# Query projection moved to a split float32r product, with high and low parts of Wq and of the normalised input

A Trainium2 kernel in raw Bass, reviewed for correctness before it was run.

## The reference

~~~python
import numpy as np
import jax
import jax.numpy as jnp
def _softmax(x, axis=-1):
    return jax.nn.softmax(x, axis=axis)
def _gelu(x):
    return jax.nn.gelu(x, approximate=True)
def _silu(x):
    return jax.nn.silu(x)
def _sigmoid(x):
    return jax.nn.sigmoid(x)
def _layernorm(x, axis=-1, eps=1e-05):
    m = jnp.mean(x, axis=axis, keepdims=True)
    v = jnp.var(x, axis=axis, keepdims=True)
    return (x - m) / jnp.sqrt(v + eps)
def _scatter_add(tgt, idx, src, axis=0):
    return tgt.at[idx].add(src)
def _segment_sum(src, seg, n):
    return jax.ops.segment_sum(src, seg, n)
kernel_name = 'mk_flamingo_gated_d1_seqx_r4_84b567'
def setup_inputs(seed: int=0):
    np.random.seed(seed)
    _w = jnp.asarray
    def _rec_inputs():
        import jax
        import jax.numpy as jnp
        _rk = jax.random.key(seed)
        x = 7.22e-05 + 1 * jax.random.normal(jax.random.fold_in(_rk, 1), (32, 256, 256), jnp.float32)
        _lenS = 256 - jax.random.randint(jax.random.fold_in(_rk, 7), (32,), 0, max(1, 256 // 4) + 1, jnp.int32)
        _lenS2 = 77 - jax.random.randint(jax.random.fold_in(_rk, 8), (32,), 0, max(1, 77 // 4) + 1, jnp.int32)
        _ctx_1024P = jax.random.normal(jax.random.fold_in(_rk, 11), (32, 16, 256), jnp.float32)
        _ctx_1024c = jax.random.dirichlet(jax.random.fold_in(_rk, 511), 0.3 * jnp.ones((16,), jnp.float32), (32, 77))
        _ctx_1024t = jnp.einsum('bsk,bkd->bsd', _ctx_1024c, _ctx_1024P)
        _ctx_1024t = _ctx_1024t * jax.lax.rsqrt(jnp.mean(jnp.square(_ctx_1024t)) + 1e-12) * 0.953939
        ctx_1024 = 4.13588e-05 + 0.999923 * (_ctx_1024t + 0.3 * jax.random.normal(jax.random.fold_in(_rk, 611), (32, 77, 256), jnp.float32))
        _validS = jnp.arange(256)[None, :] < _lenS[:, None]
        _validS2 = jnp.arange(77)[None, :] < _lenS2[:, None]
        _causal = jnp.tril(jnp.ones((256, 256), dtype=bool))
        mask_BxS2_ik0 = jnp.where(jnp.broadcast_to(_validS2[:, :], (32, 77)), 0, 1).astype(jnp.int32)
        _g = jax.random.normal(jax.random.fold_in(_rk, 9001), (2, 1), jnp.float32)
        _g = jnp.sign(_g) * jnp.maximum(jnp.abs(_g), 1.0) + (_g == 0) * 1.0
        g_xattn = _g[0]
        g_ffn = _g[1]
        return (x, ctx_1024, mask_BxS2_ik0, g_xattn, g_ffn)
    x, ctx_1024, mask_BxS2_ik0, g_xattn, g_ffn = _rec_inputs()
    def _L0_xattn_setup():
        import jax, jax.numpy as jnp
        import numpy as np
        HID_DIM = 256
        N_HEADS = 16
        HEAD_DIM = HID_DIM // N_HEADS
        def _split_heads(x, B):
            return x.reshape(B, -1, N_HEADS, HEAD_DIM).transpose(0, 2, 1, 3)
        key = jax.random.key(seed)
        ks = jax.random.split(key, 12)
        B, S, D = (4, 512, HID_DIM)
        sc = 1.0 / np.sqrt(D)
        inp = {'query': jax.random.normal(ks[0], (B, S, D), jnp.float32), 'key': jax.random.normal(ks[1], (B, S, D), jnp.float32), 'value': jax.random.normal(ks[2], (B, S, D), jnp.float32), 'mask': jax.random.randint(ks[3], (B, S), 0, 2, jnp.int32), 'Wq': jax.random.normal(ks[4], (D, D), jnp.float32) * sc, 'bq': jnp.zeros((D,), jnp.float32), 'Wk': jax.random.normal(ks[5], (D, D), jnp.float32) * sc, 'bk': jnp.zeros((D,), jnp.float32), 'Wv': jax.random.normal(ks[6], (D, D), jnp.float32) * sc, 'bv': jnp.zeros((D,), jnp.float32), 'Wfc': jax.random.normal(ks[7], (D, D), jnp.float32) * sc, 'bfc': jnp.zeros((D,), jnp.float32)}
        return inp
    _L0_xattn_all = _L0_xattn_setup()
    _L0_xattn_in = {k: v for k, v in _L0_xattn_all.items() if k in ('Wq', 'bq', 'Wk', 'bk', 'Wv', 'bv', 'Wfc', 'bfc')}
    del _L0_xattn_all
    def _L0_ffn_setup():
        import jax, jax.numpy as jnp
        import numpy as np
        NUM_EXPERTS = 8
        TOP_K = 2
        key = jax.random.key(seed)
        ks = jax.random.split(key, 5)
        B, L, E, H, N = (2, 512, 256, 512, NUM_EXPERTS)
        return {'x': jax.random.normal(ks[0], (B, L, E), dtype=jnp.float32), 'gate_kernel': jax.random.normal(ks[1], (E, N), dtype=jnp.float32) / np.sqrt(E), 'w0_kernel': jax.random.normal(ks[2], (N, E, H), dtype=jnp.float32) / np.sqrt(E), 'w1_kernel': jax.random.normal(ks[3], (N, E, H), dtype=jnp.float32) / np.sqrt(E), 'wo_kernel': jax.random.normal(ks[4], (N, H, E), dtype=jnp.float32) / np.sqrt(H)}
    _L0_ffn_all = _L0_ffn_setup()
    _L0_ffn_in = {k: v for k, v in _L0_ffn_all.items() if k in ('gate_kernel', 'w0_kernel', 'w1_kernel', 'wo_kernel')}
    del _L0_ffn_all
    return {'x': x, 'ctx_1024': ctx_1024, 'mask_BxS2_ik0': mask_BxS2_ik0, 'g_xattn': g_xattn, 'g_ffn': g_ffn, 'L0_xattn_Wq': _L0_xattn_in['Wq'], 'L0_xattn_bq': _L0_xattn_in['bq'], 'L0_xattn_Wk': _L0_xattn_in['Wk'], 'L0_xattn_bk': _L0_xattn_in['bk'], 'L0_xattn_Wv': _L0_xattn_in['Wv'], 'L0_xattn_bv': _L0_xattn_in['bv'], 'L0_xattn_Wfc': _L0_xattn_in['Wfc'], 'L0_xattn_bfc': _L0_xattn_in['bfc'], 'L0_ffn_gate_kernel': _L0_ffn_in['gate_kernel'], 'L0_ffn_w0_kernel': _L0_ffn_in['w0_kernel'], 'L0_ffn_w1_kernel': _L0_ffn_in['w1_kernel'], 'L0_ffn_wo_kernel': _L0_ffn_in['wo_kernel']}
def reference(x, ctx_1024, mask_BxS2_ik0, g_xattn, g_ffn, L0_xattn_Wq, L0_xattn_bq, L0_xattn_Wk, L0_xattn_bk, L0_xattn_Wv, L0_xattn_bv, L0_xattn_Wfc, L0_xattn_bfc, L0_ffn_gate_kernel, L0_ffn_w0_kernel, L0_ffn_w1_kernel, L0_ffn_wo_kernel):
    import jax
    import jax.numpy as jnp
    def _L0_xattn_ref(query, key, value, mask, Wq, bq, Wk, bk, Wv, bv, Wfc, bfc):
        import jax, jax.numpy as jnp
        import numpy as np
        HID_DIM = 256
        N_HEADS = 16
        HEAD_DIM = HID_DIM // N_HEADS
        def _split_heads(x, B):
            return x.reshape(B, -1, N_HEADS, HEAD_DIM).transpose(0, 2, 1, 3)
        B = query.shape[0]
        Q = _split_heads(query @ Wq.T + bq, B)
        K = _split_heads(key @ Wk.T + bk, B)
        V = _split_heads(value @ Wv.T + bv, B)
        scale = jnp.sqrt(jnp.float32(HEAD_DIM))
        energy = jnp.einsum('bhqd,bhkd->bhqk', Q, K) / scale
        energy = jnp.where(mask[:, None, None, :] == 0, jnp.float32(-10000000000.0), energy)
        attention = jax.nn.softmax(energy, axis=-1)
        x = jnp.einsum('bhqk,bhkd->bhqd', attention, V)
        x = x.transpose(0, 2, 1, 3).reshape(B, -1, HID_DIM)
        return x @ Wfc.T + bfc
    def _L0_ffn_ref(x, gate_kernel, w0_kernel, w1_kernel, wo_kernel):
        import jax, jax.numpy as jnp
        import numpy as np
        NUM_EXPERTS = 8
        TOP_K = 2
        B, L, E = x.shape
        gate_logits = jnp.einsum('ble,en->bln', x, gate_kernel)
        top_k_weights, top_k_indices = jax.lax.top_k(gate_logits, TOP_K)
        softmax_probs = jax.nn.softmax(top_k_weights.astype(jnp.float32), axis=-1)
        weights = jnp.zeros_like(gate_logits)
        b_idx = jnp.arange(B)[:, None, None]
        l_idx = jnp.arange(L)[:, None]
        weights = weights.at[b_idx, l_idx, top_k_indices].set(softmax_probs)
        layer_w0 = jnp.einsum('ble,neh->blnh', x, w0_kernel)
        layer_w1 = jnp.einsum('ble,neh->blnh', x, w1_kernel)
        layer_mult = jax.nn.silu(layer_w0) * layer_w1
        intermediate = jnp.einsum('blnh,nhe->blne', layer_mult, wo_kernel)
        output = jnp.einsum('blne,bln->ble', intermediate, weights)
        return output
    x = x + jnp.tanh(g_xattn[0]) * _L0_xattn_ref(_layernorm(x, axis=-1), ctx_1024, ctx_1024, mask_BxS2_ik0, L0_xattn_Wq, L0_xattn_bq, L0_xattn_Wk, L0_xattn_bk, L0_xattn_Wv, L0_xattn_bv, L0_xattn_Wfc, L0_xattn_bfc)
    x = x + jnp.tanh(g_ffn[0]) * _L0_ffn_ref(_layernorm(x, axis=-1), L0_ffn_gate_kernel, L0_ffn_w0_kernel, L0_ffn_w1_kernel, L0_ffn_wo_kernel)
    return x
_drawn_inputs = setup_inputs
def setup_inputs(seed=0):
    import zlib
    import numpy as np
    out = dict(_drawn_inputs(seed))
    spreads = {'L0_xattn_bq': (0.0, 0.1),
     'L0_xattn_bk': (0.0, 0.1),
     'L0_xattn_bv': (0.0, 0.1),
     'L0_xattn_bfc': (0.0, 0.1)}
    factors = {}
    for name, (base, spread) in spreads.items():
        noise = np.random.default_rng([zlib.crc32(name.encode()), seed]).standard_normal(out[name].shape)
        drawn = base * np.exp(spread * noise) if base else spread * noise
        out[name] = jnp.asarray(drawn.astype(out[name].dtype))
    for name, factor in factors.items():
        out[name] = (out[name] * factor).astype(out[name].dtype)
    return out
~~~

## The kernel before

This version passed the check below.

Parts that the change does not touch are left out, as marked.

~~~python
from contextlib import ExitStack
import concourse.bass as bass
from concourse import mybir
F32 = mybir.dt.float32
BF16 = mybir.dt.bfloat16
F32R = mybir.dt.float32r
I32 = mybir.dt.int32
U32 = mybir.dt.uint32
ALU = mybir.AluOpType
ACT = mybir.ActivationFunctionType
AX_X = mybir.AxisListType.X
P = 128
EPS = 1e-5
MASKED = -1e10
TOP_K = 2
ROW = 2
def flamingo_gated_layer(nc, x, ctx_in, mask, g_xattn, g_ffn, Wq, bq, Wk, bk, Wv, bv, Wfc, bfc,
                         gate_kernel, w0, w1, wo, out):
    B, S, D = x.shape
    K2 = ctx_in.shape[1]
    HD = 16
    H = D // HD
    QT = S // P
    NT = B * QT
    DC = D // P
    E, _, F = w0.shape
    FC = F // P
    scale = float(HD) ** -0.5
    assert QT == 2 and DC == 2 and B % 4 == 0
    HB = 512 // K2
    HC = P // HD
    S_BANKS = [(n, h, min(HB, H - h)) for n, h in enumerate(range(0, H, HB))]
    S_PIECES = [(n, c, max(h, c * HC), min(h + k, (c + 1) * HC)) for n, h, k in S_BANKS for c in range(DC)
                if max(h, c * HC) < min(h + k, (c + 1) * HC)]
    S_FULL = H // HB
    assert len(S_BANKS) == 3 and S_FULL == 2
    HK = H * K2
    CH = -(-HK // P)
    first_head = [min(P * c // K2, H - 3) for c in range(CH)]
    VW = HD + 1
    T_GROUPS = [(0, 4), (4, 8), (8, CH)]
    REGION = NT + 1
    MOE_T = NT * TOP_K + E - 1
    SPARE = MOE_T - NT * TOP_K
    RW = D + ROW
    routed = nc.dram_tensor("routed_rows", [(E * REGION + SPARE) * P, RW], F32, kind="Internal").ap()
# ... lines 47 to 49 left out
    NQ = E * DC
    QW = 2 * F + FC // DC * D
    FR = QW // F
    assert FR == 3 and FC // DC * D == F and NQ == B // 2
    EARLY = 2 * DC
    split_w = nc.dram_tensor("split_weights", [NQ, P, 2 * QW], F32, kind="Internal").ap()
    with ExitStack() as ctx, ExitStack() as attention:
        memory = ctx
        def sb(name, shape, dt=F32):
            return memory.enter_context(nc.sbuf_tensor(name, shape, dt))
        def ps(name, shape, dt=F32):
            return ctx.enter_context(nc.psum_tensor(name, shape, dt))
        def sem(name):
            return ctx.enter_context(nc.semaphore(name))
        ident = sb("ident", [P, P])
        texp_i = sb("texp_i", [P, MOE_T], I32)
        tblk_i = sb("tblk_i", [P, MOE_T], I32)
        et = sb("et", [P, 2, RW])
        hs = sb("hs", [P, F])
        ey = sb("ey", [P, 2, D])
        eid = sb("eid", [P, 4], I32)
        ewt = sb("ewt", [P, 4])
        etT = sb("etT", [P, 2, 2, DC, P], F32R)
        hgT = sb("hgT", [P, 2, FC, P], F32R)
        memory = attention
        sb("early_weights", [P, EARLY * 2 * QW])
        w_raw = sb("w_raw", [P, FR, F])
        w_part = sb("w_part", [P, 2, FR, F], F32R)
        wT = {n: sb(f"{n}T", [P, DC, D]) for n in ("wk", "wq", "wv", "wfc")}
        gate_sb = sb("gate_sb", [P, DC, E])
        bias = sb("bias", [P, 3, DC])
        bfc_rows = sb("bfc_rows", [P, D])
        gates = sb("gates", [P, 2])
        tanhg = sb("tanhg", [P, 2])
        upper = sb("upper", [P, P], BF16)
        ones = sb("ones", [P, P], BF16)
        valid = sb("valid", [P, B * K2], BF16)
        masked = sb("masked", [P, B * K2], BF16)
        own_i = sb("own_i", [P, HC], I32)
        own_f = sb("own_f", [P, HC])
        own_lt = sb("own_lt", [P, HC])
        own = sb("own", [P, HC])
        pick_key = sb("pick_key", [K2, 3 * K2], BF16)
        head_i = sb("head_i", [P, CH, H], I32)
        head_f = sb("head_f", [P, CH, H])
        head_lt = sb("head_lt", [P, CH, H])
        head_of = sb("head_of", [P, CH, 3])
        token_id = sb("token_id", [P, NT])
        token_i = sb("token_i", [P, NT], I32)
        expert_i = sb("expert_i", [P, 2, E], I32)
        expert_f = sb("expert_f", [P, 2, E])
        half_neg = sb("half_neg", [P, 2])
        neg_one = sb("neg_one", [P, 1])
        region0 = sb("region0", [P, E])
        pad_rows = sb("pad_rows", [P, RW])
        pad_i = sb("pad_i", [P, 1], I32)
        xb = sb("xb", [P, 2, QT, D])
        xg = sb("xg", [P, 2, QT, D])
        cb = sb("cb", [K2, 2, D])
        xn = sb("xn", [P, QT, D])
        xnT = sb("xnT", [P, DC, S])
        ctxT = sb("ctxT", [P, DC, K2])
        vparts = sb("vparts", [K2, 3, D], BF16)
        vrest = sb("vrest", [K2, D])
        qT = sb("qT", [P, 2, 2, DC, S], F32R)
        kT = sb("kT", [P, DC, K2])
        kT2 = sb("kT2", [P, 2, DC, K2], F32R)
        kbd = sb("kbd", [P, 2, 2, DC, HC, K2], F32R)
        share = sb("share", [P, P], BF16)
        mrow = sb("mrow", [P, 2, K2], BF16)
        vbd = sb("vbd", [P, 2, CH, 3, VW])
        prob = sb("prob", [P, 2, CH * P])
        probT = sb("probT", [P, CH, P])
        mx = sb("mx", [P, 2, H])
        neg_mx = sb("neg_mx", [P, 2, H - S_FULL * HB])
        rden = sb("rden", [P, H])
# ... lines 126 to 172 left out
        mask_sb = prob[:].rearrange("p t n -> p (t n)").bitcast(I32)[:, 0:B * K2]
        attention.close()
        memory = ctx
        w_all = sb("w_all", [P, NQ, 2, FR, F], F32R)
        banks4 = ps("banks4", [P, 4, 512])
        psS, psK, psY = banks4[:, 0:3], banks4[:, 3], banks4[:, 3, D:2 * D]
        psT = ps("psT", [P, 512])
        psG = ps("psG", [P, 512])
        psA = ps("psA", [P, 512])
        psB = ps("psB", [P, 512])
        raw_in, const_in, mask_in, gates_in = sem("raw_in"), sem("const_in"), sem("mask_in"), sem("gates_in")
        raw_w, w_lo, w_hi, split_out, w_in = sem("raw_w"), sem("w_lo"), sem("w_hi"), sem("split_out"), sem("w_in")
        gate_in, x_in, ctx_in_s = sem("gate_in"), [sem("x_in0"), sem("x_in1")], [sem("ctx_in0"), sem("ctx_in1")]
        x1_out, pad_out, scattered = [sem("x1_out0"), sem("x1_out1")], sem("pad_out"), [sem(f"scattered{j}") for j in range(4)]
        iota_done, ident_done, dv_const = sem("iota_done"), sem("ident_done"), sem("dv_const")
        wT_ps, wT_sb, tanh_done, valid_done = sem("wT_ps"), sem("wT_sb"), sem("tanh_done"), sem("valid_done")
        stat1, mvar1, eps1, rstd1, xn_done = sem("stat1"), sem("mvar1"), sem("eps1"), sem("rstd1"), sem("xn_done")
        xg_done, kbd_done, mrow_done = sem("xg_done"), sem("kbd_done"), sem("mrow_done")
        ctxT_ps, ctxT_sb, xT_ps, xT_sb = sem("ctxT_ps"), sem("ctxT_sb"), sem("xT_ps"), sem("xT_sb")
        k_ps, k_sb, q_ps, q_sb, v_ps, v_sb = (sem(n) for n in ("k_ps", "k_sb", "q_ps", "q_sb", "v_ps", "v_sb"))
        q_lo, k_raw, k_hi = sem("q_lo"), sem("k_raw"), sem("k_hi")
        half_done = sem("half_done")
        neg1_done, neg2_done = sem("neg1_done"), sem("neg2_done")
        v_nat, v_part, v_rest = sem("v_nat"), sem("v_part"), sem("v_rest")
        s_ps, s_max, s_sub, p_done = sem("s_ps"), sem("s_max"), sem("s_sub"), sem("p_done")
        s_neg, s_heads = sem("s_neg"), sem("s_heads")
        t_ps, t_sb, o_ps, o_rec, o_sb = sem("t_ps"), sem("t_sb"), sem("o_ps"), sem("o_rec"), sem("o_sb")
        oT_ps, oT_sb, y_ps, x1_done = sem("oT_ps"), sem("oT_sb"), sem("y_ps"), sem("x1_done")
        stat2, mvar2, eps2, rstd2, xn2_done = sem("stat2"), sem("mvar2"), sem("eps2"), sem("rstd2"), sem("xn2_done")
        n2T_ps, n2T_sb, g_ps, r_ps = sem("n2T_ps"), sem("n2T_sb"), sem("g_ps"), sem("r_ps")
        l_cp, l_max, l_idx, l_idf, l_oh, l_any, gap_done = (
            sem(n) for n in ("l_cp", "l_max", "l_idx", "l_idf", "l_oh", "l_any", "gap_done"))
        egap_done, w_sum, w_rec, w_one, w_done = (sem(n) for n in ("egap_done", "w_sum", "w_rec", "w_one", "w_done"))
        pos_done, base_done, pick_done, slotf_done, slot_done = (
            sem(n) for n in ("pos_done", "base_done", "pick_done", "slotf_done", "slot_done"))
        row_copy, row_id = sem("row_copy"), sem("row_id")
        passed = {e.engine: sem(f"passed{n}") for n, e in enumerate((nc.sync, nc.gpsimd, nc.vector))}
        tab, tab_done = sem("tab"), sem("tab_done")
        et_in, etT_ps, etT_hi, etT_lo, h0_ps, h1_ps = [sem("et_in0"), sem("et_in1")], sem("etT_ps"), sem("etT_hi"), sem("etT_lo"), sem("h0_ps"), sem("h1_ps")
        hs_done, hg_done, hgT_ps, hgT_hi, hgT_lo, ey_ps, ey_done, eid_done, added = (
            sem(n) for n in ("hs_done", "hg_done", "hgT_ps", "hgT_hi", "hgT_lo", "ey_ps", "ey_done", "eid_done", "added"))
        CONST_LOADS = 1 + 3 * 2
        N_IOTA = 8
        UNR = 2
        LOOPS = B // UNR
        PEELED = 2
# ... lines 219 to 252 left out
        def _(sp):
            def load_batch(b, u):
                sp.dma_start(xb[:, u], x_t[b] if isinstance(b, int) else x_t[bass.ds(b, 1)].rearrange("o p t d -> p (o t) d")).then_inc(x_in[u], 16)
                sp.dma_start(cb[:, u], ctx_in[b] if isinstance(b, int) else ctx_in[bass.ds(b, 1)].rearrange("o k d -> k (o d)")).then_inc(ctx_in_s[u], 16)
            sp.dma_start(xb[:, 0], x_t[0]).then_inc(x_in[0], 16)
            sp.dma_start(cb[:, 0], ctx_in[0]).then_inc(ctx_in_s[0], 16)
# ... lines 259 to 275 left out
            def store_piece(q):
                sp.wait_ge(w_lo, FR * (q + 1))
                dst = split_w[q] if isinstance(q, int) else split_w[bass.ds(q, 1)].rearrange("o p n -> p (o n)")
                sp.dma_start(dst, w_part[:].rearrange("p s r f -> p (s r f)").bitcast(F32)).then_inc(split_out, 16)
            def fetch_part(q, part):
                if q or part:
# ... lines 282 to 284 left out
            def store_x1(i, slot_):
                sp.wait_ge(x1_done, i + 1)
                dst = out[i * P:(i + 1) * P, :] if isinstance(i, int) else out[bass.ds(i * P, P), :]
                sp.dma_start(dst, x1[:, slot_]).then_inc(x1_out[slot_], 16)
            def batch(b, u, n):
                if below(b, B - 2):
# ... lines 291 to 315 left out
            for done in (*scattered, tab_done):
                sp.wait_ge(done, 32 * NT // 4 if done is not tab_done else 1)
            for done in et_in:
                sp.wait_ge(done, 16)
# ... lines 320 to 324 left out
        def _(gp):
# ... lines 326 to 395 left out
            def split_low(q, r):
                after(gp, (w_hi, FR * q + r + 1))
                gp.tensor_tensor(w_part[:, 1, r], w_raw[:, r], w_part[:, 0, r].bitcast(F32), ALU.subtract).then_inc(w_lo, 1)
            def batch(b, u, n):
                more, more2 = below(b, B - 1), below(b, B - 2)
                for t in range(QT):
# ... lines 402 to 409 left out
                    if t == 1 and more:
                        residual(b + 1, 1 - u, n + u)
                    if t == 0 and more2:
                        rstd_1(b + 2)
                    if known(i, 2):
# ... lines 415 to 437 left out
            def add_rows(t, u):
                after(gp, (ey_done, t + 1), (eid_done, 2 * (t + 1)), *([(added, 16 * t)] if known(t, 1) else []))
                gp.indirect_dma_start(out=out, out_offset=bass.IndirectOffsetOnAxis(ap=eid[:, u:u + 1], axis=0),
                                      in_=ey[:, u % 2, :], in_offset=None, compute_op=ALU.add).then_inc(added, 16)
# ... lines 442 to 455 left out
            for t in range(MOE_T - 2, MOE_T):
                add_rows(t, t % 4)
            gp.wait_ge(added, 16 * MOE_T)
        @block.scalar
        def _(act):
            act.dma_start(mask_sb, mask.rearrange("b k -> (b k)").rearrange("(o n) -> o n", o=1).to_broadcast([P, B * K2])).then_inc(mask_in, 16)
            act.dma_start(gates[:, 0:1], gx.to_broadcast([P, 1])).then_inc(gates_in, 16)
            act.dma_start(gates[:, 1:2], gf.to_broadcast([P, 1])).then_inc(gates_in, 16)
            act.dma_start(bfc_rows[:], bfc.rearrange("(o d) -> o d", o=1).to_broadcast([P, D])).then_inc(const_in, 16)
            with nc.allow_non_contiguous_dma(reason="biases, one word a partition"):
                for n, v in enumerate((bq, bk, bv)):
                    for a in range(DC):
                        act.dma_start(bias[:, n, a:a + 1], v[a * P:(a + 1) * P].rearrange("(q o) -> q o", o=1)).then_inc(const_in, 16)
            act.wait_ge(gates_in, 32)
            act.activation(tanhg[:], gates[:], ACT.Tanh).then_inc(tanh_done, 1)
            for n, name in enumerate(wT):
                act.wait_ge(wT_ps, n + 1)
                act.copy(wT[name][:].rearrange("p c d -> p (c d)"), banks4[:, n]).then_inc(wT_sb, 1)
            act.wait_ge(const_in, 16 * CONST_LOADS)
            def ctx_evac(b):
                act.wait_ge(ctxT_ps, b + 1)
                if known(b, 1):
                    act.wait_ge(v_nat, b)
                act.copy(ctxT[:].rearrange("p c k -> p (c k)"), psK[:, 0:DC * K2]).then_inc(ctxT_sb, 1)
            def norm_1(b, u):
                act.wait_ge(rstd1, b + 1)
                if known(b, 1):
                    act.wait_ge(xT_ps, b)
                for t in range(QT):
                    act.activation(xn[:, t], xb[:, u, t], ACT.Identity, bias=shift1[:, t:t + 1], scale=rs1[:, t:t + 1]).then_inc(xn_done, 1)
            def x_evac(b):
                act.wait_ge(xT_ps, b + 1)
                act.copy(xnT[:].rearrange("p c s -> p (c s)"), psA[:]).then_inc(xT_sb, 1)
            def q_evac(b, u):
                act.wait_ge(q_ps, b + 1)
                for a in range(DC):
                    act.activation(qT[:, u, 0, a], psA[:, a * S:(a + 1) * S], ACT.Identity, bias=bias[:, 0, a:a + 1]).then_inc(q_sb, 1)
            def t_evac(i, g):
                c0, c1 = T_GROUPS[g]
                act.wait_ge(t_ps, 3 * i + g + 1)
                if known(i, 1) and g == 0:
                    act.wait_ge(o_ps, i)
                act.copy(probT[:, c0:c1].rearrange("p c q -> p (c q)"), psT[:, 0:(c1 - c0) * P]).then_inc(t_sb, 1)
            def exp_scores(i, t):
                act.wait_ge(s_neg, i + 1)
                for j, h in enumerate(range(S_FULL * HB, H)):
                    act.activation(prob[:, t, h * K2:(h + 1) * K2], psS[:, S_FULL, j * K2:(j + 1) * K2], ACT.Exp,
                                   bias=neg_mx[:, t, j:j + 1], scale=scale).then_inc(s_heads, 1)
# ... lines 504 to 511 left out
            def n2_evac(i):
                act.wait_ge(n2T_ps, i + 1)
                act.copy(xn2T[:].rearrange("p c q -> p (c q)"), psG[:, 0:D]).then_inc(n2T_sb, 1)
            def l_evac(i):
                act.wait_ge(g_ps, i + 1)
                if known(i, 1):
                    act.wait_ge(l_idx, i)
                act.copy(logit[:], psG[:, D:D + E]).then_inc(l_cp, 1)
            def exp_gap(i):
                act.wait_ge(gap_done, i + 1)
# ... lines 522 to 528 left out
            def split_high(q, r):
                act.wait_ge(raw_w, 16 * 3 * (q + 1))
                if known(q, 1):
                    act.wait_ge(split_out, 16 * q)
                act.copy(w_part[:, 0, r], w_raw[:, r]).then_inc(w_hi, 1)
            def copy_row(i, u4):
                act.wait_ge(xn2_done, i + 1)
                act.copy(rows[:, u4, 1, 0:D], rows[:, u4, 0, 0:D]).then_inc(row_copy, 1)
            def v_first(b):
                act.wait_ge(v_nat, b + 1)
                act.copy(vparts[:, 0], psA[0:K2, 0:D]).then_inc(v_part, 1)
            norm_1(0, 0)
            ctx_evac(0)
# ... lines 542 to 597 left out
            def e_evac(t, u):
                act.wait_ge(etT_ps, t + 1)
                act.copy(etT[:, u % 2, 0].rearrange("p c q -> p (c q)"), psG[:, 0:D]).then_inc(etT_hi, 1)
            def silu(t, u):
                act.wait_ge(h0_ps, t + 1)
                if known(t, 1):
                    act.wait_ge(hgT_ps, t)
                act.activation(hs[:], banks4[:, u % 2], ACT.Silu).then_inc(hs_done, 1)
            def g_evac(t):
                act.wait_ge(hgT_ps, t + 1)
                if known(t, 1):
                    act.wait_ge(ey_ps, t)
                act.copy(hgT[:, 0].rearrange("p c q -> p (c q)"), psT[:]).then_inc(hgT_hi, 1)
            def y_evac(t, u):
                act.wait_ge(ey_ps, t + 1)
# ... lines 613 to 628 left out
        def _(dve):
# ... lines 630 to 667 left out
                dve.tensor_copy(vbd[:, u, :, :, HD], head_of[:]).then_inc(valid_done, 1)
            dve.wait_ge(mask_in, 16)
            dve.tensor_scalar(valid[:], mask_sb, 0, None, ALU.not_equal).then_inc(valid_done, 1)
            dve.tensor_scalar(masked[:], mask_sb, 0, MASKED / scale, ALU.is_equal, ALU.mult).then_inc(valid_done, 1)
            dve.wait_ge(const_in, 16 * CONST_LOADS)
            dve.wait_ge(tanh_done, 1)
            dve.tensor_scalar(bfc_rows[:], bfc_rows[:], tanhg[:, 0:1], None, ALU.mult).then_inc(valid_done, 1)
            dve.wait_ge(valid_done, 22 + CH)
            dve.memset(prob[:, :, HK:CH * P], 0.0).then_inc(valid_done, 1)
            dve.wait_ge(ident_done, 2)
            dve.tensor_copy(pick_key[:].rearrange("p (o k) -> p o k", o=3), ident[0:K2, 0:K2].rearrange("p (o k) -> p o k", o=1).to_broadcast([K2, 3, K2])).then_inc(valid_done, 1)
            dve.wait_ge(valid_done, 24 + CH)
            dve.engine_nop().then_inc(dv_const, 1)
            def biased_low(dst, ps_part, bias_part, high):
                return dve.scalar_tensor_tensor(out=dst, in0=ps_part, scalar=bias_part, in1=high.bitcast(F32), op0=ALU.add, op1=ALU.subtract)
            def q_low(b, u):
                dve.wait_ge(q_sb, DC * (b + 1))
                for a in range(DC):
                    biased_low(qT[:, u, 1, a], psA[:, a * S:(a + 1) * S], bias[:, 0, a:a + 1], qT[:, u, 0, a]).then_inc(q_lo, 1)
            def k_evac(b):
                dve.wait_ge(k_ps, b + 1)
                if known(b, 1):
                    dve.wait_ge(kbd_done, 2 * DC * b)
                for a in range(DC):
                    dve.scalar_tensor_tensor(out=kT[:, a], in0=psK[:, a * K2:(a + 1) * K2], scalar=bias[:, 1, a:a + 1],
                                             in1=valid[:, bass.ds(b * K2, K2)], op0=ALU.add, op1=ALU.mult).then_inc(k_raw, 1)
            def k_split(b, part):
                dve.wait_ge(k_raw, DC * (b + 1))
                if part == 0:
                    dve.tensor_copy(kT2[:, 0], kT[:]).then_inc(k_hi, 1)
                else:
                    dve.wait_ge(k_hi, b + 1)
                    dve.tensor_tensor(kT2[:, 1], kT[:], kT2[:, 0].bitcast(F32), ALU.subtract).then_inc(k_sb, 1)
            def v_split(b, part):
                if part == 0:
                    dve.wait_ge(v_part, 3 * b + 1)
                    dve.tensor_tensor(vrest[:], psA[0:K2, 0:D], vparts[:, 0], ALU.subtract).then_inc(v_rest, 1)
                elif part == 1:
                    dve.wait_ge(v_rest, b + 1)
                    dve.tensor_copy(vparts[:, 1], vrest[:]).then_inc(v_part, 1)
                else:
                    dve.wait_ge(v_part, 3 * b + 2)
                    dve.tensor_tensor(vparts[:, 2], vrest[:], vparts[:, 1], ALU.subtract).then_inc(v_part, 1)
            def v_evac(b, u):
                dve.wait_ge(v_ps, b + 1)
                dve.tensor_tensor(vbd[:, u, :, :, 0:HD].rearrange("p c h d -> p (c h) d"),
                                  psA[:, 0:CH * 3 * HD].rearrange("p (n d) -> p n d", d=HD),
                                  head_of[:].rearrange("p c (h o) -> p (c h) o", o=1).to_broadcast([P, CH * 3, HD]), ALU.mult).then_inc(v_sb, 1)
            split = S_FULL * HB
            S_PARTS = [(psS[:, 0:S_FULL, 0:HB * K2].rearrange("p n (h k) -> p n h k", k=K2), 0, S_FULL, HB),
# ... lines 718 to 725 left out
            def s_shift(i, t):
                sv, h0, n, k = S_PARTS[0]
                dve.tensor_tensor(prob[:, t, h0 * K2:(h0 + n * k) * K2].rearrange("p (n h k) -> p n h k", n=n, k=K2), sv,
                                  mx[:, t, h0:h0 + n * k].rearrange("p (n h o) -> p n h o", n=n, o=1).to_broadcast([P, n, k, K2]),
                                  ALU.subtract).then_inc(s_sub, 1)
            def o_norm(i):
                dve.wait_ge(o_ps, i + 1)
# ... lines 733 to 737 left out
            def residual_1(i, u, t, b):
# ... lines 739 to 746 left out
                dve.bn_stats(st2[:], x1[:, t]).then_inc(stat2, 1)
                after(dve, (stat2, i + 1), *([(rstd2, i)] if known(i, 1) else []))
                dve.bn_aggr(mv2[:], st2[:]).then_inc(mvar2, 1)
            def choose(i):
# ... lines 751 to 754 left out
                if known(i, 1):
                    dve.wait_ge(egap_done, i)
                dve.tensor_tensor(gap[:], top[:, 1:2], top[:, 0:1], ALU.subtract).then_inc(gap_done, 1)
                dve.wait_ge(l_idx, i + 1)
                dve.tensor_copy(topf[:], topi[:, 0:TOP_K]).then_inc(l_idf, 1)
# ... lines 760 to 762 left out
                dve.tensor_tensor(chosen_any[:], chosen[:, 0], chosen[:, 1], ALU.add).then_inc(l_any, 1)
            def free_rows(i, part):
                if part == 0:
                    dve.wait_ge(r_ps, i + 1)
                    dve.tensor_tensor(pos[:], psG[:, D + E:D + 2 * E], base[:], ALU.add).then_inc(pos_done, 1)
                else:
                    dve.wait_ge(pos_done, i + 1)
                    dve.tensor_tensor(base[:], psG[:, D + 2 * E:D + 3 * E], base[:], ALU.add).then_inc(base_done, 1)
            def place(i, u4):
                dve.tensor_tensor(picked[:], chosen[:], pos[:].rearrange("p (o e) -> p o e", o=1).to_broadcast([P, TOP_K, E]), ALU.mult).then_inc(pick_done, 1)
                dve.wait_ge(pick_done, i + 1)
                dve.tensor_reduce(slotf[:], picked[:], AX_X, ALU.add).then_inc(slotf_done, 1)
                dve.wait_ge(slotf_done, i + 1)
                dve.tensor_copy(slot[:, u4], slotf[:]).then_inc(slot_done, 1)
                dve.wait_ge(base_done, i + 1)
            k_evac(0)
            k_split(0, 0)
            k_split(0, 1)
            q_low(0, 0)
            for part in range(3):
                v_split(0, part)
            v_evac(0, 0)
            for part in range(2):
                s_largest(0, 0, part)
            s_negate(0, 0)
            s_shift(0, 0)
            k_evac(1)
            k_split(1, 0)
            k_split(1, 1)
            def batch(b, u, n):
                more, more2 = below(b, B - 1), below(b, B - 2)
                for t in range(QT):
                    i = b * QT + t
                    u4 = u * QT + t
                    keys = t == 0 and known(b, 1) and more
                    softmax = t == 0 or more
                    placed = known(i, 3)
                    if keys:
                        k_evac(b + 1)
                    if t == 1 and more:
                        v_split(b + 1, 0)
                    if softmax:
                        s_largest(i + 1, 1 - t, 0)
# ... lines 806 to 813 left out
                    if placed:
                        free_rows(i - 3, 1)
                    if t == 1 and more:
                        v_split(b + 1, 1)
                    if softmax:
                        s_negate(i + 1, 1 - t)
                    if t == 1 and more:
                        v_split(b + 1, 2)
                    if softmax:
                        s_shift(i + 1, 1 - t)
                    if t == 0 and more:
                        q_low(b + 1, 1 - u)
                    if t == 0 and more2:
                        stats_1(b + 2, u, n + 1)
                    o_norm(i)
                    if t == 1 and more:
                        v_evac(b + 1, 1 - u)
                    if known(i, 1):
                        residual_1(i - 1, u if t else 1 - u, 1 - t, b if t else b - 1)
                    if known(i, 3):
                        place(i - 3, (u4 - 3) % 4)
                    if known(i, 2):
                        choose(i - 2)
            batches(dve, batch)
            free_rows(NT - 3, 0)
            free_rows(NT - 3, 1)
            residual_1(NT - 1, 1, 1, B - 1)
            place(NT - 3, 1)
            choose(NT - 2)
            free_rows(NT - 2, 0)
            free_rows(NT - 2, 1)
            place(NT - 2, 2)
            choose(NT - 1)
            free_rows(NT - 1, 0)
            free_rows(NT - 1, 1)
            place(NT - 1, 3)
            steps = [0]
            def step(m):
                m.then_inc(tab, 1)
                steps[0] += 1
                dve.wait_ge(tab, steps[0])
            step(dve.tensor_copy(base_i[:], base[:]))
            step(dve.tensor_tensor(cnt_f[:], base[:], region0[:], ALU.subtract))
            step(dve.tensor_scalar(cnt_f[:], cnt_f[:], float(P - 1), None, ALU.add))
            step(dve.tensor_copy(cnt_i[:], cnt_f[:]))
# ... lines 859 to 872 left out
            def glu(t, u):
                dve.wait_ge(h1_ps, t + 1)
                dve.wait_ge(hs_done, t + 1)
                dve.tensor_tensor(hs[:], banks4[:, 2 + u % 2], hs[:], ALU.mult).then_inc(hg_done, 1)
            def g_low(t):
                dve.wait_ge(hgT_hi, t + 1)
                dve.tensor_tensor(hgT[:, 1].rearrange("p c q -> p (c q)"), psT[:], hgT[:, 0].rearrange("p c q -> p (c q)").bitcast(F32),
                                  ALU.subtract).then_inc(hgT_lo, 1)
            def e_low(t, u):
                dve.wait_ge(etT_hi, t + 1)
                dve.tensor_tensor(etT[:, u % 2, 1].rearrange("p c q -> p (c q)"), psG[:, 0:D],
                                  etT[:, u % 2, 0].rearrange("p c q -> p (c q)").bitcast(F32), ALU.subtract).then_inc(etT_lo, 1)
                if known(t, 4):
                    dve.wait_ge(added, 16 * (t - 3))
# ... lines 887 to 898 left out
        def _(pe):
            pe.wait_ge(ident_done, 2)
            pe.wait_ge(raw_in, 16 * 4)
            for n in range(4):
                for c in range(DC):
                    for o in range(DC):
                        m = pe.transpose(banks4[:, n, (c * DC + o) * P:(c * DC + o + 1) * P], raw[:, n, o, c * P:(c + 1) * P], ident[:])
                m.then_inc(wT_ps, 1)
            PARTS = ((0, 0), (0, 1), (1, 0))
            def ctx_T(b, u, n):
# ... lines 909 to 914 left out
            def keys(b):
                pe.wait_ge(ctxT_sb, b + 1)
                for a in range(2):
                    for c in range(DC):
                        m = pe.matmul(psK[:, a * K2:(a + 1) * K2], wT["wk"][:, c, a * P:(a + 1) * P], ctxT[:, c], start=(c == 0), stop=(c == DC - 1))
                m.then_inc(k_ps, 1)
            def x_T(b):
                pe.wait_ge(xn_done, QT * (b + 1))
                if known(b, 1):
                    pe.wait_ge(v_sb, b)
                for c in range(DC):
                    for t in range(QT):
                        m = pe.transpose(psA[:, c * S + t * P:c * S + (t + 1) * P], xn[:, t, c * P:(c + 1) * P], ident[:])
                m.then_inc(xT_ps, 1)
            def queries(b, a):
                pe.wait_ge(xT_sb, b + 1)
                for c in range(DC):
                    m = pe.matmul(psA[:, a * S:(a + 1) * S], wT["wq"][:, c, a * P:(a + 1) * P], xnT[:, c], start=(c == 0), stop=(c == DC - 1))
                if a == DC - 1:
                    m.then_inc(q_ps, 1)
            def values(b):
                pe.wait_ge(q_lo, DC * (b + 1))
                for c in range(DC):
                    m = pe.matmul(psA[0:K2, 0:D], ctxT[:, c], wT["wv"][:, c], start=(c == 0), stop=(c == DC - 1))
                m.then_inc(v_nat, 1)
            def flatten_values(b):
                pe.wait_ge(v_part, 3 * (b + 1))
                for j in range(CH):
                    s = P * j % K2
                    h = first_head[j]
                    for n in range(3):
                        m = pe.matmul(psA[:, j * 3 * HD:(j + 1) * 3 * HD], pick_key[:, s:s + P], vparts[:, n, h * HD:(h + 3) * HD], start=(n == 0), stop=(n == 2))
                m.then_inc(v_ps, 1)
            def scores(i, u, t, b):
# ... lines 949 to 991 left out
            def project(i):
                pe.wait_ge(oT_sb, DC * (i + 1))
                for c in range(DC):
                    m = pe.matmul(psY, onT[:, c], wT["wfc"][:, c], start=(c == 0), stop=(c == DC - 1))
                m.then_inc(y_ps, 1)
            def n2_T(i, u4):
                pe.wait_ge(xn2_done, i + 1)
                if known(i, 1):
                    pe.wait_ge(base_done, i)
                for c in range(DC):
                    m = pe.transpose(psG[:, c * P:(c + 1) * P], rows[:, u4, 0, c * P:(c + 1) * P], ident[:])
                m.then_inc(n2T_ps, 1)
            def gate(i):
                pe.wait_ge(n2T_sb, i + 1)
                for c in range(DC):
                    m = pe.matmul(psG[:, D:D + E], xn2T[:, c], gate_sb[:, c], start=(c == 0), stop=(c == DC - 1))
                m.then_inc(g_ps, 1)
            def rank(i):
                pe.wait_ge(l_any, i + 1)
                pe.matmul(psG[:, D + E:D + 2 * E], upper[:], chosen_any[:], start=True, stop=True)
                pe.matmul(psG[:, D + 2 * E:D + 3 * E], ones[:], chosen_any[:], start=True, stop=True).then_inc(r_ps, 1)
            pe.wait_ge(wT_sb, 4)
            ctx_T(0, 0, 0)
            x_T(0)
            keys(0)
            queries(0, 0)
            queries(0, 1)
            values(0)
            pe.wait_ge(dv_const, 2)
            pe.wait_ge(gate_in, 16)
            flatten_values(0)
            ctx_T(1, 1, 0)
            scores(0, 0, 0, 0)
            keys(1)
            x_T(1)
            prob_T(0, 0, 0)
            scores(1, 0, 1, 0)
            def batch(b, u, n):
                more, more2 = below(b, B - 1), below(b, B - 2)
                for t in range(QT):
                    i = b * QT + t
                    u4 = u * QT + t
                    prob_T(i, t, 1)
                    if t == 0 and more:
                        queries(b + 1, 0)
                    if t == 0:
                        if more:
                            pe.wait_ge(k_raw, DC * (b + 2))
                    elif more2:
                        pe.wait_ge(ctxT_sb, b + 3)
                    if known(i, 1):
                        o_T(i - 1)
                    if known(i, 3):
                        rank(i - 3)
                    if t == 0 and more:
                        queries(b + 1, 1)
                    attend(i, u, b, 0)
# ... lines 1049 to 1051 left out
                    if known(i, 2):
                        n2_T(i - 2, (u4 - 2) % 4)
                    if t == 1 and more:
                        flatten_values(b + 1)
                    if known(i, 1):
                        project(i - 1)
                    if known(i, 2):
                        gate(i - 2)
                    if t == 1 and more2:
                        x_T(b + 2)
                    if t == 0 and more:
                        values(b + 1)
                    if t == 0 or more:
                        prob_T(i + 1, 1 - t, 0)
                    if more:
                        scores(i + 2, 1 - u, t, b + 1)
                    if more2:
                        if known(i, 1):
                            pe.wait_ge(x1_done, i)
# ... lines 1071 to 1149 left out
            UNROLL = 8
# ... lines 1151 to 1153 left out
_INS = ["x", "ctx_1024", "mask_BxS2_ik0", "g_xattn", "g_ffn",
# ... lines 1155 to 1157 left out
def kernel(**inputs):
# ... lines 1159 to 1164 left out
    for name in _INS:
        a = _np.ascontiguousarray(inputs[name])
        arrays[f"in_{name}_dram"] = a
        args.append(nc.dram_tensor(f"in_{name}_dram", a.shape, _mybir.dt.from_np(a.dtype), kind="ExternalInput").ap())
    B, S, D = inputs["x"].shape
    args.append(nc.dram_tensor("out_0_dram", (B * S + P, D), F32, kind="ExternalOutput").ap())
# ... lines 1171 to 1174 left out
~~~

## The change

The query projection ran as plain fp32 matmuls. It now runs as three float32r products, high×high, low×high and high×low, accumulated in one PSUM group per half of the output. ScalarE writes the rounded high parts of the transposed Wq and of each transposed normalised batch. VectorE subtracts each high part from the PSUM original to get the low part, once for the weight and once per batch, and two new semaphores tell TensorE when those are ready.

~~~diff
--- before.py
+++ after.py
@@ -74,9 +74,9 @@
         memory = attention
         sb("early_weights", [P, EARLY * 2 * QW])
         w_raw = sb("w_raw", [P, FR, F])
         w_part = sb("w_part", [P, 2, FR, F], F32R)
-        wT = {n: sb(f"{n}T", [P, DC, D]) for n in ("wk", "wq", "wv", "wfc")}
+        wT = {n: sb(f"{n}T", [P, DC, D]) for n in ("wk", "wv", "wfc")}
         gate_sb = sb("gate_sb", [P, DC, E])
         bias = sb("bias", [P, 3, DC])
         bfc_rows = sb("bfc_rows", [P, D])
         gates = sb("gates", [P, 2])
@@ -106,9 +106,10 @@
         xb = sb("xb", [P, 2, QT, D])
         xg = sb("xg", [P, 2, QT, D])
         cb = sb("cb", [K2, 2, D])
         xn = sb("xn", [P, QT, D])
-        xnT = sb("xnT", [P, DC, S])
+        xnT = sb("xnT", [P, 2, DC, S], F32R)
+        wqT = sb("wqT", [P, 2, DC, D], F32R)
         ctxT = sb("ctxT", [P, DC, K2])
         vparts = sb("vparts", [K2, 3, D], BF16)
         vrest = sb("vrest", [K2, D])
         qT = sb("qT", [P, 2, 2, DC, S], F32R)
@@ -184,9 +185,9 @@
         raw_w, w_lo, w_hi, split_out, w_in = sem("raw_w"), sem("w_lo"), sem("w_hi"), sem("split_out"), sem("w_in")
         gate_in, x_in, ctx_in_s = sem("gate_in"), [sem("x_in0"), sem("x_in1")], [sem("ctx_in0"), sem("ctx_in1")]
         x1_out, pad_out, scattered = [sem("x1_out0"), sem("x1_out1")], sem("pad_out"), [sem(f"scattered{j}") for j in range(4)]
         iota_done, ident_done, dv_const = sem("iota_done"), sem("ident_done"), sem("dv_const")
-        wT_ps, wT_sb, tanh_done, valid_done = sem("wT_ps"), sem("wT_sb"), sem("tanh_done"), sem("valid_done")
+        wT_ps, wT_sb, wq_lo, xT_lo, tanh_done, valid_done = sem("wT_ps"), sem("wT_sb"), sem("wq_lo"), sem("xT_lo"), sem("tanh_done"), sem("valid_done")
         stat1, mvar1, eps1, rstd1, xn_done = sem("stat1"), sem("mvar1"), sem("eps1"), sem("rstd1"), sem("xn_done")
         xg_done, kbd_done, mrow_done = sem("xg_done"), sem("kbd_done"), sem("mrow_done")
         ctxT_ps, ctxT_sb, xT_ps, xT_sb = sem("ctxT_ps"), sem("ctxT_sb"), sem("xT_ps"), sem("xT_sb")
         k_ps, k_sb, q_ps, q_sb, v_ps, v_sb = (sem(n) for n in ("k_ps", "k_sb", "q_ps", "q_sb", "v_ps", "v_sb"))
@@ -467,11 +468,12 @@
                     for a in range(DC):
                         act.dma_start(bias[:, n, a:a + 1], v[a * P:(a + 1) * P].rearrange("(q o) -> q o", o=1)).then_inc(const_in, 16)
             act.wait_ge(gates_in, 32)
             act.activation(tanhg[:], gates[:], ACT.Tanh).then_inc(tanh_done, 1)
-            for n, name in enumerate(wT):
+            for n, name in enumerate(("wk", "wq", "wv", "wfc")):
                 act.wait_ge(wT_ps, n + 1)
-                act.copy(wT[name][:].rearrange("p c d -> p (c d)"), banks4[:, n]).then_inc(wT_sb, 1)
+                dst = wqT[:, 0] if name == "wq" else wT[name][:]
+                act.copy(dst.rearrange("p c d -> p (c d)"), banks4[:, n]).then_inc(wT_sb, 1)
             act.wait_ge(const_in, 16 * CONST_LOADS)
             def ctx_evac(b):
                 act.wait_ge(ctxT_ps, b + 1)
                 if known(b, 1):
@@ -484,9 +486,9 @@
                 for t in range(QT):
                     act.activation(xn[:, t], xb[:, u, t], ACT.Identity, bias=shift1[:, t:t + 1], scale=rs1[:, t:t + 1]).then_inc(xn_done, 1)
             def x_evac(b):
                 act.wait_ge(xT_ps, b + 1)
-                act.copy(xnT[:].rearrange("p c s -> p (c s)"), psA[:]).then_inc(xT_sb, 1)
+                act.copy(xnT[:, 0].rearrange("p c s -> p (c s)"), psA[:]).then_inc(xT_sb, 1)
             def q_evac(b, u):
                 act.wait_ge(q_ps, b + 1)
                 for a in range(DC):
                     act.activation(qT[:, u, 0, a], psA[:, a * S:(a + 1) * S], ACT.Identity, bias=bias[:, 0, a:a + 1]).then_inc(q_sb, 1)
@@ -679,8 +681,12 @@
             dve.wait_ge(valid_done, 24 + CH)
             dve.engine_nop().then_inc(dv_const, 1)
             def biased_low(dst, ps_part, bias_part, high):
                 return dve.scalar_tensor_tensor(out=dst, in0=ps_part, scalar=bias_part, in1=high.bitcast(F32), op0=ALU.add, op1=ALU.subtract)
+            def x_low(b):
+                dve.wait_ge(xT_sb, b + 1)
+                dve.tensor_tensor(xnT[:, 1].rearrange("p c s -> p (c s)"), psA[:], xnT[:, 0].rearrange("p c s -> p (c s)").bitcast(F32),
+                                  ALU.subtract).then_inc(xT_lo, 1)
             def q_low(b, u):
                 dve.wait_ge(q_sb, DC * (b + 1))
                 for a in range(DC):
                     biased_low(qT[:, u, 1, a], psA[:, a * S:(a + 1) * S], bias[:, 0, a:a + 1], qT[:, u, 0, a]).then_inc(q_lo, 1)
@@ -774,8 +780,12 @@
                 dve.tensor_reduce(slotf[:], picked[:], AX_X, ALU.add).then_inc(slotf_done, 1)
                 dve.wait_ge(slotf_done, i + 1)
                 dve.tensor_copy(slot[:, u4], slotf[:]).then_inc(slot_done, 1)
                 dve.wait_ge(base_done, i + 1)
+            dve.wait_ge(wT_sb, 2)
+            dve.tensor_tensor(wqT[:, 1].rearrange("p c d -> p (c d)"), banks4[:, 1], wqT[:, 0].rearrange("p c d -> p (c d)").bitcast(F32),
+                              ALU.subtract).then_inc(wq_lo, 1)
+            x_low(0)
             k_evac(0)
             k_split(0, 0)
             k_split(0, 1)
             q_low(0, 0)
@@ -786,8 +796,9 @@
                 s_largest(0, 0, part)
             s_negate(0, 0)
             s_shift(0, 0)
             k_evac(1)
+            x_low(1)
             k_split(1, 0)
             k_split(1, 1)
             def batch(b, u, n):
                 more, more2 = below(b, B - 1), below(b, B - 2)
@@ -833,8 +844,10 @@
                     if known(i, 3):
                         place(i - 3, (u4 - 3) % 4)
                     if known(i, 2):
                         choose(i - 2)
+                    if t == 1 and more2:
+                        x_low(b + 2)
             batches(dve, batch)
             free_rows(NT - 3, 0)
             free_rows(NT - 3, 1)
             residual_1(NT - 1, 1, 1, B - 1)
@@ -927,10 +940,12 @@
                         m = pe.transpose(psA[:, c * S + t * P:c * S + (t + 1) * P], xn[:, t, c * P:(c + 1) * P], ident[:])
                 m.then_inc(xT_ps, 1)
             def queries(b, a):
                 pe.wait_ge(xT_sb, b + 1)
-                for c in range(DC):
-                    m = pe.matmul(psA[:, a * S:(a + 1) * S], wT["wq"][:, c, a * P:(a + 1) * P], xnT[:, c], start=(c == 0), stop=(c == DC - 1))
+                pe.wait_ge(xT_lo, b + 1)
+                for j, (w, x_part) in enumerate(((0, 0), (1, 0), (0, 1))):
+                    for c in range(DC):
+                        m = pe.matmul(psA[:, a * S:(a + 1) * S], wqT[:, w, c, a * P:(a + 1) * P], xnT[:, x_part, c], start=(j + c == 0), stop=(j + c == DC + 1))
                 if a == DC - 1:
                     m.then_inc(q_ps, 1)
             def values(b):
                 pe.wait_ge(q_lo, DC * (b + 1))
@@ -1010,8 +1025,9 @@
                 pe.wait_ge(l_any, i + 1)
                 pe.matmul(psG[:, D + E:D + 2 * E], upper[:], chosen_any[:], start=True, stop=True)
                 pe.matmul(psG[:, D + 2 * E:D + 3 * E], ones[:], chosen_any[:], start=True, stop=True).then_inc(r_ps, 1)
             pe.wait_ge(wT_sb, 4)
+            pe.wait_ge(wq_lo, 1)
             ctx_T(0, 0, 0)
             x_T(0)
             keys(0)
             queries(0, 0)
~~~

## The check

The check is the build for the chip, then a run in the instruction-level simulator with its race detector on. The run must end, and the outputs must be finite and agree with the reference within bounds. The ways it can end:

A. it passes
B. a data race: two accesses to the same memory (SBUF, PSUM or DRAM) that nothing orders, a PSUM bank conflict among them
C. a semaphore race: a wait that different increments can meet, or an increment or clear that is not ordered with a wait and can change what the wait sees
D. deadlock or hang: instructions wait on each other for ever, whether the build finds the cycle, the simulator stops, or the run times out
E. NaN or inf turns up in an output or on the way
F. wrong values: finite, but they differ from the reference by more than the check allows
G. a read of memory that was never written or still holds another tile's data, or an access out of bounds
H. the build refuses the kernel: no space, an operand or instruction that the hardware rules do not allow, or a check of the builder such as low-precision accumulation
I. the chip stops the program with an error

## The review, before the run

**psA, the busiest bank.** `x_T(b)` writes it and ScalarE's `x_evac(b)` reads it. The new `x_low(b)` reads it after `dve.wait_ge(xT_sb, b + 1)`, so the two readers never share the bank at once. The next writer is `queries(b, 0)`, which now also has `pe.wait_ge(xT_lo, b + 1)`. In the PE order shown, no psA writer falls between `x_T(b+2)` at t=1 and `queries(b+2, 0)` at t=0 of the next batch. `flatten_values(b+1)` comes before and `values` after. Safe.

**xnT, single-buffered.** `x_evac(b+1)` overwrites part 0, which `x_low(b)` and `queries(b)` read. It waits for `xT_ps`, raised by `x_T(b+1)`. PE issues that after `queries(b)`, which had waited for `xT_lo`. The same chain through `xT_sb` covers the overwrite of part 1. Safe.

**wqT and banks4[:, 1].** ScalarE keeps the order wk, wq, wv, wfc, so index 1 is still Wq. `dve.wait_ge(wT_sb, 2)` means that copy has finished. ScalarE then works on banks 2 and 3 while VectorE reads bank 1. PE waits for `wT_sb` 4 and `wq_lo` 1 before any later write or read. Safe.

**Counts.** `xT_lo` rises at `x_low(0)`, `x_low(1)` and `x_low(b + 2)` for b = 0..29. That is 32 increments for 32 batches, and queries wait for b + 1. `xT_sb` still gives one per batch. `wq_lo` gives one. Each new semaphore has one producing engine.

**Accumulation flags.** j runs 0..2 and c 0..1. `j + c == 0` holds only for the first matmul, and `j + c == DC + 1 == 3` only for (2, 1). The second half's start clears the bank's bits only after the first half is complete, and nothing adds to that half later.

**Deadlock at start.** VectorE does `wq_lo`, then `x_low(0)`, then `k_evac(0)`. PE needs `wq_lo` before `ctx_T(0)` and `x_T(0)`. No visible VectorE wait ahead of `wq_lo` needs that later PE work. `x_low(1)` follows `k_evac(1)`, so psK is released first. `x_T(1)` needs `v_sb` 1, which VectorE gave earlier.

**Deadlock in the loop.** `x_low(b + 2)` ends trip i = 2b+1. `x_T(b+2)` needs `v_sb` b+2, from `v_evac(b + 1)` earlier in that trip. It follows `gate(i-2)`, which `choose(i-2)` already awaited through the logit copy. ScalarE's batch body is hidden. It must run `x_evac(b+2)` before `exp_scores(i+2)`, because the maxima for that come from VectorE's next trip. PE wants `queries(b+2, 0)` early in the next trip, so an early `x_evac` is the natural order, but no shown line proves it.

**Space.** wT loses 2 KiB, wqT takes 4 KiB and xnT grows by 2 KiB, so 4 KiB more per partition. The shown persistent and attention tensors come to about 175 KB before and 179 KB after. The later `w_all` phase takes 196,608 + 15,976 = 212,584 bytes, against about 208 KiB (212,992) usable by the Trainium skill's SBUF page. The hidden tensors (rows, x1, raw and small tables) therefore have about 33 KB. An estimate of 22 to 30 KB fits. The mask alias on `prob` shows space has been counted closely.

**Shapes and dtypes.** Each flattened view is [128, 512], matching psA or a bank. The low parts are written as F32R, with the high part bitcast to F32, the same form as `e_low` and `g_low`. Only one VectorE input is in PSUM. All six matmuls per half have both operands F32R, with 256 output columns.

**Numerics.** Only the low×low term is dropped, as in the existing splits. A flipped top-2 choice from a near tie is possible but unlikely. All parts are written before they are read.

Least trust: the SBUF total, then ScalarE's hidden place for `x_evac(b+2)`.

A 79%, B 3%, C 1%, D 5%, E 0.5%, F 3%, G 0.5%, H 7.5%, I 0.5%

Forecast: A.

## The result

The version passed the check. It also gave the right result on a Trainium2 chip.

## Which parts matter

Each of these was run through the same check:

- the change without its part at lines 471 to 488 (from `for n, name in enumerate(wT):`) of the kernel before: was refused by the build ("ValueError: Input dims and shape must have the same length. input_dims = [["p"], ["c"], ["s"]], input_shape = [128, 2, 2, 256] /   line 1186, in kernel: flamingo_gated_layer(nc, *args) /   line 460, in flamingo_gated_layer: @block.scalar")

## Why

The riskiest place is psA, because the change gives its transposes a second reader. ScalarE copies the bank to `xnT[:, 0]`, and VectorE then subtracts that copy from the same bank. `x_low` opens with `dve.wait_ge(xT_sb, b + 1)`, so the two reads are in sequence and the high part is complete when it is subtracted.

The next writer of psA is `queries(b, 0)`, which now also has `pe.wait_ge(xT_lo, b + 1)`. With `xT_sb` alone, TensorE could overwrite the bank while VectorE still read it, and could read `xnT[:, 1]` before it was written (not run).

Nothing shown slips in between. In trip t = 1 TensorE calls `flatten_values(b + 1)` before `x_T(b + 2)`. `x_T` also waits for `v_sb`, so VectorE has drained the value product first.

`xnT` has one buffer, and the order of TensorE's work makes that enough. `x_T(b + 1)` follows both halves of `queries(b)` in code order. It raises `xT_ps`, which `x_evac(b + 1)` awaits before overwriting part 0. `x_low(b + 1)` then awaits `xT_sb` before overwriting part 1.

The counts match. `x_low(0)`, `x_low(1)` and `x_low(b + 2)` for b = 0 to 29 give 32 increments of `xT_lo` for 32 batches. The condition `t == 1 and more2` is the one under which TensorE calls `x_T(b + 2)`.

The place of the calls on VectorE matters too. `x_low(1)` stands after `v_evac(0, 0)` and `k_evac(1)`. TensorE's `x_T(1)` waits for `v_sb` 1. Had `x_low(1)` stood before `v_evac(0, 0)`, VectorE would have waited for a transpose that itself waited for VectorE (not run). In the loop, `x_low(b + 2)` is the last call of the trip, behind `v_evac(b + 1, 1 - u)`, which feeds the same wait.

At the start, `dve.wait_ge(wT_sb, 2)` means the Wq copy from bank 1 has ended. TensorE's new `pe.wait_ge(wq_lo, 1)` stands before `queries` reads `wqT[:, 1]` and before `scores` writes that bank.

Only the part at lines 471 to 488 was tested by leaving it out. Without it the build stops with "Input dims and shape must have the same length", since the old `xnT[:].rearrange("p c s -> p (c s)")` meets the shape [128, 2, 2, 256].

The same part prevents a second fault that this refusal hides. `enumerate(wT)` would now run over three names, so `wT_sb` would stop at 3 under `pe.wait_ge(wT_sb, 4)`. Bank 1, which holds Wq, would also go to the `wv` copy (not run apart from the refusal).

The accumulation flags hold for six matmuls: `j + c == 0` is true only at (0, 0), and `j + c == DC + 1` only at (2, 1). The second half's start comes after the first half is complete, so clearing the bank's written-bits costs nothing.

The three products leave out only low×low, as the visible high and low splits of the other operands suggest is usual here. The pass shows the error is within bounds, not by how much. The build shows that 4 KiB more per partition fits.

The code shown does not settle ScalarE's place for `x_evac(b + 2)`. Nor does it settle what holds back the later `w_all` loads, whose bytes may overlap `xnT` and `wqT`. For these the pass and the right result on the chip are the evidence.

## On a chip

The Trainium skill's PSUM page says that two engines on one bank and quadrant at once raise a collision error on the chip, so the new ScalarE, VectorE and TensorE sequence on psA has to hold under real timing, not only in the simulator. Here a chip run also gave the right result. How closely the simulator's float32r rounding follows the chip's rests on nothing shown.

## The review in hindsight

The forecast was right. The step that decided it was the psA trace: it named both readers, quoted `pe.wait_ge(xT_lo, b + 1)` as the new guard on the next writer, and followed TensorE's order from `x_T(b+2)` to the following `queries`. The count of 32 increments answered the semaphore question, and the remark that VectorE gives `v_sb` 1 before `x_low(1)` answered the deadlock at the start. For the loop the review rightly said that ScalarE's hidden body left the matter unproven.

Two gaps remain. `w_all` was treated only as a question of space. Because it is allocated after `attention.close()`, its loads may land on `xnT` and `wqT`, and the review did not ask what orders them after the last `queries`.

It also noted that ScalarE keeps the order of the four names, but did not say why this had to be written out: with `wq` gone from `wT`, the old loop would have given three increments against a wait for 4.

## What to carry to other kernels

When a PSUM result gains a second reader on another engine, order the two reads one after the other and make sure that the bank's next writer waits until both are done; the PSUM page says the chip does not arbitrate, and that two engines reading one bank and quadrant at once collide too. Then check where the new read stands in its engine's order against whatever the producer waits for. When a buffer gains a dimension, revisit every view of it: here one view left in the old form was enough for the build to refuse the kernel.
